# A change to a kernel

A Trainium2 kernel in raw Bass. Each change is traced through the code before it is run; then its result is given, and at the end why.

## The inputs

From the reference program:

~~~python
kernel_name = 'mk_recurrent_d1_jaxref_r8_9edaf7'
_drawn_inputs = setup_inputs
def setup_inputs(seed: int=0):
    np.random.seed(seed)
    _w = jnp.asarray
    def _L0_attn_setup():
        import jax, jax.numpy as jnp
        import numpy as np
        import math
        B, S, D = (1, 256, 512)
        H, KV, HD = (32, 8, 128)
        GROUPS = H // KV
        SYS_LEN, IMG_LEN = (35, 72)
        ENH, SUP = (1.5, 0.5)
        ROPE_BASE = 10000.0
        def _rope_cos_sin(seq_len, dtype):
            inv_freq = 1.0 / ROPE_BASE ** (jnp.arange(0, HD, 2, dtype=jnp.float32) / HD)
            pos = jnp.arange(seq_len, dtype=jnp.float32)
            freqs = pos[:, None] * inv_freq[None, :]
            emb = jnp.concatenate([freqs, freqs], axis=-1)
            return (jnp.cos(emb).astype(dtype), jnp.sin(emb).astype(dtype))
        def _rotate_half(x):
            x1, x2 = (x[..., :HD // 2], x[..., HD // 2:])
            return jnp.concatenate([-x2, x1], axis=-1)
        key = jax.random.key(seed)
        ks = jax.random.split(key, 5)
        scale = 0.02
        return {'hidden_states': jax.random.normal(ks[0], (B, S, D), dtype=jnp.float32), 'wq': jax.random.normal(ks[1], (H * HD, D), dtype=jnp.float32) * scale, 'wk': jax.random.normal(ks[2], (KV * HD, D), dtype=jnp.float32) * scale, 'wv': jax.random.normal(ks[3], (KV * HD, D), dtype=jnp.float32) * scale, 'wo': jax.random.normal(ks[4], (D, H * HD), dtype=jnp.float32) * scale}
    _L0_attn_in = _L0_attn_setup()
    def _L0_ffn_setup():
        import jax, jax.numpy as jnp
        import numpy as np
        LORA_SCALE = 16.0 / jnp.sqrt(16.0)
        TOP_K = 2
        key = jax.random.key(seed)
        k1, k2, k3, k4 = jax.random.split(key, 4)
        B_, S, D, O, E, R = (4, 256, 512, 512, 4, 16)
        x = jax.random.normal(k1, (B_, S, D), dtype=jnp.float32)
        router_w = jax.random.normal(k2, (E, D), dtype=jnp.float32) * 0.02
        A = jax.random.normal(k3, (E, R, D), dtype=jnp.float32) * 0.02
        B = jax.random.normal(k4, (O,), dtype=jnp.float32)
        B = jax.random.normal(k4, (E, O, R), dtype=jnp.float32) * 0.02
        return {'x': x, 'router_w': router_w, 'A': A, 'B': B}
    _L0_ffn_in = _L0_ffn_setup()
    _d = {'L0_attn_hidden_states': _L0_attn_in['hidden_states'], 'L0_attn_wq': _L0_attn_in['wq'], 'L0_attn_wk': _L0_attn_in['wk'], 'L0_attn_wv': _L0_attn_in['wv'], 'L0_attn_wo': _L0_attn_in['wo'], 'L0_ffn_router_w': _L0_ffn_in['router_w'], 'L0_ffn_A': _L0_ffn_in['A'], 'L0_ffn_B': _L0_ffn_in['B']}
    _x0 = _d['L0_attn_hidden_states']
    _d['L0_attn_hidden_states'] = jax.random.normal(jax.random.fold_in(jax.random.key(seed), 1), (8, 256, 512), dtype=_x0.dtype)
    del _x0
    return _d
def setup_inputs(seed=0):
    import zlib
    import numpy as np
    out = dict(_drawn_inputs(seed))
    spreads = {}
    factors = {'L0_attn_wq': 8.0,
     'L0_attn_wk': 8.0,
     'L0_attn_wv': 8.0,
     'L0_attn_wo': 8.0,
     'L0_ffn_router_w': 8.0,
     'L0_ffn_A': 8.0,
     'L0_ffn_B': 8.0}
    for name, (base, spread) in spreads.items():
        noise = np.random.default_rng([zlib.crc32(name.encode()), seed]).standard_normal(out[name].shape)
        drawn = base * np.exp(spread * noise) if base else spread * noise
        out[name] = jnp.asarray(drawn.astype(out[name].dtype))
    for name, factor in factors.items():
        out[name] = (out[name] * factor).astype(out[name].dtype)
    return out
~~~

## The kernel

This version passes the check below. Parts that the changes do not touch are left out, as marked.

~~~python
from contextlib import ExitStack
import numpy as np
import concourse.bass as bass
from concourse import mybir
F32 = mybir.dt.float32
F32R = mybir.dt.float32r
ALU = mybir.AluOpType
ACT = mybir.ActivationFunctionType
AX = mybir.AxisListType
P = 128
BATCHES, SEQ, DM = 8, 256, 512
HEADS, KV_HEADS, HD = 32, 8, 128
GROUP = HEADS // KV_HEADS
EXPERTS, RANK = 4, 16
LORA_SCALE = 16.0 / 16.0 ** 0.5
SYS_LEN, IMG_LEN, ENHANCE, SUPPRESS = 35, 72, 1.5, 0.5
ROPE_BASE = 10000.0
EPS = 1e-5
TOKENS = BATCHES * SEQ
TILES = TOKENS // P
BLOCK = 2 * SEQ
BLOCKS = TOKENS // BLOCK
BLOCK_TILES = BLOCK // P
UNITS = KV_HEADS * BLOCKS
ITEMS = 4 * UNITS
DC = DM // P
ROWS = P + SEQ
MASKED = 3.0e38
WK, WQ, WV, WO = 0, 1, 5, 6
CHUNKS = 10
AR = EXPERTS * RANK + EXPERTS
T_COSQ, T_SINQ, T_COSK, T_SINK, T_MASK, T_RATIO, T_IDENT = 0, 256, 512, 768, 1024, 1280, 1408
T_COLS = 1536
K, H0, H1, H2, H3 = range(5)
KINDS = ["k", "h0", "h1", "h2", "h3"]
BUF = {K: 0, H0: 1, H1: 0, H2: 1, H3: 1}
V, VT0, VT1 = 5, 6, 7
def build(nc, x, w_seq, a_r, b_t, tables, out):
    g_dram = nc.dram_tensor("gate_scratch", (TILES, P, DM), F32).ap()
# ... lines 40 to 42 left out
    with ctx:
        def sb(name, shape, dt=F32, scope=ctx):
            return scope.enter_context(nc.sbuf_tensor(name, shape, dt))
        def pb(name, shape):
            return ctx.enter_context(nc.psum_tensor(name, shape, F32))
        def sem(name):
            return ctx.enter_context(nc.semaphore(name))
# ... lines 50 to 55 left out
        AR_END = TILES * DM - ffn_bytes // 4 + DC * AR
# ... lines 57 to 67 left out
        bT = sb("bT", [EXPERTS * RANK, DM], F32, ffn_scope)
        gm_T = sb("gm_T", [EXPERTS * RANK, BLOCK], F32, ffn_scope)
        silu = sb("silu", [P, 2, DM], F32, ffn_scope)
        ffn_scope.close()
        y_sum = sb("y_sum", [P, TILES, DM])
        w_hi = sb("w_hi", [P, CHUNKS, 512], F32R)
        w_lo = sb("w_lo", [P, CHUNKS, 512], F32R)
# ... lines 75 to 91 left out
        stats = sb("stats", [P, BLOCK_TILES, 6])
        meanvar = sb("meanvar", [P, TILES, 2])
        rstd = sb("rstd", [P, TILES])
        minus_half = sb("minus_half", [P, TILES])
        attn_hi = sb("attn_hi", [P, GROUP, BLOCK], F32R)
        attn_lo = sb("attn_lo", [P, GROUP, BLOCK], F32R)
# ... lines 98 to 106 left out
        landing = [raw[:, 0, :], raw[:, 1, :], v_T[:, :], probs[:, :, :].rearrange("p h k -> p (h k)")[:, 0:512]]
        first_banks = [t_ps[:, 0, :], t_ps[:, 1, :], pv_ps[:, :], o_ps[:, :]]
        tables_in = sem("tables_in")
        x_in = [sem(f"x_in{b}") for b in range(BLOCKS)]
        x0_in = [sem(f"x0_in{t}") for t in range(BLOCK_TILES)]
        ar_in = sem("ar_in")
        bT_in = sem("bT_in")
        stat_done = sem("stat_done")
        aggr_done = sem("aggr_done")
# ... lines 116 to 118 left out
        norm_done = sem("norm_done")
        xpose_done = sem("xpose_done")
        xhi_done = sem("xhi_done")
        xlo_done = sem("xlo_done")
# ... lines 123 to 158 left out
        pT_ready = sem("pT_ready")
        pv_done = sem("pv_done")
        attnhi_done = sem("attnhi_done")
        attn_ready = sem("attn_ready")
        o_done = sem("o_done")
        y_added = sem("y_added")
        y_cleared = sem("y_cleared")
        xg_in = sem("xg_in")
        y_gated = sem("y_gated")
        y_final = sem("y_final")
        out_done = sem("out_done")
        X_FIRST = 2 * BLOCK_TILES
        steps = [("x", t) for t in range(X_FIRST, TILES)]
        for b in range(BLOCKS):
            steps += [("ar", b), ("mt", b)]
        steps += [("route", 0), ("route", 1)]
        for b in range(BLOCKS):
            steps += [("gt", b)] + [("d", BLOCK_TILES * b + t) for t in range(BLOCK_TILES)]
        places = [(0, 0, 3)] + [(0, j, p) for j in (1, 2) for p in (0, 1, 3)]
        places += [(0, 3, 0), (0, 3, 1), (0, 3, 3)]
        places += [(1, 0, 0), (1, 0, 1), (1, 0, 3), (1, 1, 0), (1, 1, 3), (1, 2, 1), (1, 2, 3), (1, 3, 2), (1, 3, 3)]
        for u in range(2, BLOCKS):
            places += [(u, j, p) for j in range(4) for p in ((0, 1, 3), (0, 3), (1, 3), (0, 1, 3))[j]]
        side_plan, through_ps = {}, 0
        for place, (what, i) in zip(places, steps):
            side_plan[place] = (what, i, through_ps)
            through_ps += what != "route"
        assert len(places) >= len(steps)
        SIDE_X = TILES - X_FIRST
        def side_uses(u, j, p):
            return sum(1 for at, (what, _, _) in side_plan.items() if at < (u, j, p) and what != "route")
        def wait_side(eng, uses):
            if uses > SIDE_X:
                eng.wait_ge(side_out, uses - SIDE_X)
            elif uses:
                eng.wait_ge(xlo_done, X_FIRST + uses)
        silu_at = {i: before + 1 - SIDE_X for what, i, before in side_plan.values() if what == "d"}
        def side_at(u, j, p):
            return side_plan.get((u, j, p)) if isinstance(u, int) else None
        block = ctx.enter_context(nc.Block())
        FINAL = UNITS - BLOCKS
        LAST = UNITS - 1
        def slots(eng, u):
            return {c: (4 * u + c if isinstance(u, int) else eng.snap(4 * u + c)) for c in range(-4, 6)}
        def units(eng, u):
            return [u + c if isinstance(u, int) or c == 0 else eng.snap(u + c) for c in range(3)]
        def is_unit(u, n):
            return isinstance(u, int) and u == n
        def value(eng, v):
            return v if isinstance(v, int) else eng.snap(v)
        @block.sync
        def _(sp):
            for t in range(BLOCK_TILES):
                sp.dma_start(x_sb[:, t, :], x_t[t, :, :]).then_inc(x0_in[t], 16)
            for c in range(len(landing)):
                sp.dma_start(landing[c], w_seq[c, :, :]).then_inc(raw_in[c % 2], 16)
            for b in range(1, BLOCKS):
                sp.dma_start(x_sb[:, BLOCK_TILES * b:BLOCK_TILES * (b + 1), :],
                             x_t[BLOCK_TILES * b:BLOCK_TILES * (b + 1), :, :].rearrange("t p d -> p t d"))\
                  .then_inc(x_in[b], 16)
            for c in range(len(landing), WO + 2):
                before = c - len(landing) if c < WO else c - 2
                sp.wait_ge(w_ready[before], 1)
                sp.dma_start(raw[:, c % 2, :], w_seq[c, :, :]).then_inc(raw_in[c % 2], 16)
            sp.wait_ge(xpose_done, -(-AR_END // DM))
            sp.dma_start(ar_raw[:, :, :], a_r).then_inc(ar_in, 16)
            sp.wait_ge(xpose_done, TILES)
            sp.dma_start(bT[:, :], b_t).then_inc(bT_in, 16)
            def load_chunk(g, c):
                before = (c - 2) % CHUNKS
                sp.wait_ge(w_ready[before], value(sp, g + 1 if c >= 2 else g))
                sp.dma_start(raw[:, c % 2, :], w_seq[value(sp, g * CHUNKS + c), :, :]).then_inc(raw_in[c % 2], 16)
            with sp.Fori(0, KV_HEADS - 1) as g:
                for c in range(WO + 2, CHUNKS):
                    load_chunk(g, c)
                g_next = sp.snap(g + 1)
                for c in range(WO + 2):
                    load_chunk(g_next, c)
            for c in range(WO + 2, CHUNKS):
                load_chunk(KV_HEADS - 1, c)
            for r in range(2):
                sp.wait_ge(gate_out[r], 16 * TILES // 2)
            for c in range(CHUNKS - 2, CHUNKS):
                sp.wait_ge(w_ready[c], KV_HEADS)
            with sp.Fori(0, TILES) as t:
                sp.dma_start(raw[:, 0, :], x_t[t, :, :]).then_inc(xg_in, 16)
                sp.dma_start(raw[:, 1, :], g_dram[t, :, :]).then_inc(xg_in, 16)
                sp.wait_ge(y_final, value(sp, t + 1))
                sp.dma_start(out_t[t, :, :], y_sum[:, t, :]).then_inc(out_done, 16)
            sp.wait_ge(out_done, 16 * TILES)
        @block.gpsimd
        def _(pool):
            nc.gpsimd.memset(minus_half[:, :], -0.5).then_inc(half_done, 1)
            nc.gpsimd.memset(zero[:, :], 0.0).then_inc(zero_done, 1)
            pool.wait_ge(half_done, 1)
            pool.wait_ge(zero_done, 1)
            def inverse_std(b):
                s = slice(BLOCK_TILES * b, BLOCK_TILES * (b + 1))
                pool.wait_ge(vareps_done, b + 1)
                nc.gpsimd.tensor_tensor(rstd[:, s], meanvar[:, s, 1], minus_half[:, s], ALU.pow).then_inc(rstd_done, 1)
            def split(g, c):
                r = c % 2
                pool.wait_ge(raw_in[r], value(pool, 16 * (CHUNKS // 2 * g + c // 2 + 1)))
                nc.gpsimd.tensor_tensor(w_hi[:, c, :], raw[:, r, :], zero[:, 0:1].to_broadcast([P, 512]),
                                        ALU.add).then_inc(whi_done, 1)
                pool.wait_ge(whi_done, value(pool, CHUNKS * g + c + 1))
                nc.gpsimd.tensor_tensor(w_lo[:, c, :], raw[:, r, :], w_hi[:, c, :].bitcast(F32),
                                        ALU.subtract).then_inc(w_ready[c], 1)
            def sin_product(kind, count):
                s = T_SINK if kind == K else T_SINQ
                v = rot[:, BUF[kind], :].rearrange("p (b t) -> p b t", b=2)
                pool.wait_ge(rot_done[kind], count)
                nc.gpsimd.tensor_tensor(v, v, tab[:, s:s + SEQ].unsqueeze(1).to_broadcast([P, 2, SEQ]),
                                        ALU.mult).then_inc(sin_done[kind], 1)
            def first_low(c):
                src = landing[c] if c < len(landing) else raw[:, c % 2, :]
                pool.wait_ge(whi_done, c + 1)
                nc.gpsimd.tensor_tensor(w_lo[:, c, :], src, w_hi[:, c, :].bitcast(F32), ALU.subtract)\
                    .then_inc(w_ready[c], 1)
            inverse_std(0)
            for c in range(WQ + 2):
                first_low(c)
            inverse_std(1)
            first_low(WQ + 2)
            pool.wait_ge(tables_in, 16)
            sin_product(K, 1)
            sin_product(H0, 1)
            first_low(WQ + 3)
            sin_product(H1, 1)
            first_low(WV)
            sin_product(H2, 1)
            inverse_std(2)
            inverse_std(3)
            def group(g, g_next):
                u0 = value(pool, 4 * g)
                for i in range(BLOCKS):
                    last = g_next is None and i == BLOCKS - 1
                    own = value(pool, u0 + i + 1)
                    ahead = None if last else value(pool, u0 + i + 2)
                    for j in range(4):
                        if j == 0:
                            sin_product(H3, own)
                        if i == 0 and j == 2:
                            pool.wait_ge(proj_done[VT1], own)
                            split(g, WO)
                            split(g, WO + 1)
                        if j > 0 and not last:
                            sin_product((K, H0)[j - 1] if j < 3 else H1, ahead)
                        if i == 0 and j == 2:
                            split(g, WO + 2)
                            split(g, WO + 3)
                        if j == 3 and not last:
                            sin_product(H2, ahead)
                        if g_next is None:
                            continue
                        used = value(pool, 4 * g + 4) if (i, j) in ((2, 2), (2, 3), (3, 0), (3, 1), (3, 2)) else None
                        if (i, j) == (2, 2):
                            pool.wait_ge(proj_done[K], used)
                            split(g_next, WK)
                        elif (i, j) in ((2, 3), (3, 0), (3, 1)):
                            h = {(2, 3): 0, (3, 0): 1, (3, 1): 2}[i, j]
                            pool.wait_ge(proj_done[H0 + h], used)
                            split(g_next, WQ + h)
                        elif (i, j) == (3, 2):
                            pool.wait_ge(proj_done[H3], used)
                            split(g_next, WQ + 3)
                            pool.wait_ge(proj_done[V], used)
                            split(g_next, WV)
            with pool.Fori(0, KV_HEADS - 1) as g:
                group(g, pool.snap(g + 1))
            group(KV_HEADS - 1, None)
        def three_pass(dst, w, x0):
            for c in range(DC):
                for n, (a, x) in enumerate(((0, xT_hi), (0, xT_lo), (1, xT_hi))):
                    mm = nc.tensor.matmul(dst, w(a, c), x[:, c, bass.ds(x0, BLOCK)], start=(c == 0 and n == 0),
                                          stop=(c == DC - 1 and n == 2))
            return mm
        def turn_x(t, bank):
            nc.tensor.wait_ge(norm_done, t + 1)
            for c in range(DC):
                mm = nc.tensor.transpose(bank[:, c * P:(c + 1) * P], x_sb[:, t, c * P:(c + 1) * P], ident)
            return mm.then_inc(xpose_done, 1)
        def pe_side(u, j, p):
            side = side_at(u, j, p)
            if side is None:
                return
            pe = nc.tensor
# ... lines 346 to 353 left out
            if what == "x":
                pe.wait_ge(norm_done, i + 1)
                for c in range(DC):
                    mm = nc.tensor.transpose(o_ps[:, c * P:(c + 1) * P], x_sb[:, i, c * P:(c + 1) * P], ident)
                mm.then_inc(xpose_done, 1)
            elif what == "ar":
                if i == 0:
                    pe.wait_ge(ar_done, 1)
                    pe.wait_ge(xlo_done, TILES)
                three_pass(o_ps[0:AR, :], lambda w, c: (ar_hi, ar_lo)[w][:, c, :], BLOCK * i).then_inc(side_ps, 1)
            elif what == "mt":
# ... lines 365 to 368 left out
            elif what == "gt":
                if i == 0:
                    pe.wait_ge(gm_done, 1)
                    pe.wait_ge(bT_in, 16)
                for t in range(BLOCK_TILES):
                    mm = nc.tensor.transpose(o_ps[0:EXPERTS * RANK, t * P:(t + 1) * P],
                                             mid[:, t0 + t, 0:EXPERTS * RANK], ident)
                mm.then_inc(side_ps, 1)
            else:
                t = i % BLOCK_TILES
                nc.tensor.matmul(o_ps[:, :], gm_T[:, t * P:(t + 1) * P], bT[:, :], start=True, stop=True)\
                    .then_inc(side_ps, 1)
        def project(kind, bank, chunk, x0, weights):
            nc.tensor.wait_ge(w_ready[chunk], weights)
            three_pass(bank[:, :], lambda w, c: (w_hi, w_lo)[w][:, chunk, c * P:(c + 1) * P], x0)\
                .then_inc(proj_done[kind], 1)
        def scores(b, hp):
            k0, k1 = slice(SEQ * b, SEQ * b + P), slice(SEQ * b, SEQ * b + SEQ)
            for h in range(2):
                head = 2 * hp + h
                nc.tensor.matmul(s_ps[:, h, 0:2 * P].rearrange("p (s k) -> p s k", s=2), q_hi[:, head, k0],
                                 k_parts[:, :, k0], start=True, stop=False)
                nc.tensor.matmul(s_ps[:, h, 0:P], q_lo[:, head, k0], k_hi[:, k0], start=False, stop=True)
                late = slice(SEQ * b + P, SEQ * b + SEQ)
                for n, (a, k) in enumerate(((q_hi, k_hi), (q_hi, k_lo), (q_lo, k_hi))):
                    mm = nc.tensor.matmul(s_ps[:, h, 2 * P:], a[:, head, late], k[:, k1], start=(n == 0), stop=(n == 2))
            mm.then_inc(scores_done, 1)
# ... lines 396 to 408 left out
        def output_tile(at, j, first_tile=False):
            pe = nc.tensor
            b, t = ((j - 3) % 4) // 2, ((j - 3) % 4) % 2
            pe.wait_ge(attn_ready, at(-1 if t == 0 else -2))
            if not first_tile:
                pe.wait_ge(y_added, at(-3))
            rows = slice(SEQ * b + P * t, SEQ * b + P * (t + 1))
            for h in range(GROUP):
                for i, (a, w) in enumerate(((attn_hi, w_hi), (attn_hi, w_lo), (attn_lo, w_hi))):
                    mm = nc.tensor.matmul(o_ps[:, :], a[:, h, rows], w[:, WO + h, :], start=(h == 0 and i == 0),
                                          stop=(h == GROUP - 1 and i == 2))
            mm.then_inc(o_done, 1)
        def pe_unit(u):
            pe = nc.tensor
            first, last = is_unit(u, 0), is_unit(u, LAST)
            c0, c1, c2 = units(pe, u)
            n4 = slots(pe, u)
            x_own = value(pe, (u % BLOCKS) * BLOCK)
            x_next = value(pe, ((u + 1) % BLOCKS) * BLOCK)
            w_own = value(pe, u // BLOCKS + 1)
            w_next = value(pe, (u + 1) // BLOCKS + 1)
            for j in range(4):
                n = n4[j]
                def tile_out():
                    if first and j < 3:
                        return
                    if j == 3:
                        for h in range(GROUP):
                            pe.wait_ge(w_ready[WO + h], w_own)
                    if isinstance(u, int) and u < BLOCKS:
                        wait_side(pe, side_uses(u, j, 2 if j != 2 else 0))
                    output_tile(lambda c: n4[j + c], j, first_tile=first)
                if j == 2:
                    tile_out()
                pe_side(u, j, 0)
                if j == 0:
                    pe.wait_ge(cos_done[H2], c1)
                    pe.wait_ge(cos_done[H1], c1)
                    project(H3, bank_a, WQ + 3, x_own, w_own)
                    pe_side(u, j, 1)
                    project(V, bank_b, WV, x_own, w_own)
                elif j in (1, 2):
# ... lines 451 to 459 left out
                    if not last:
                        if j == 1:
                            if isinstance(u, int) and u < BLOCKS - 1:
                                pe.wait_ge(xlo_done, BLOCK_TILES * (u + 2))
                            project(K, bank_b, WK, x_next, w_next)
                        else:
                            pe.wait_ge(cos_done[K], c2)
                            project(H0, bank_b, WQ, x_next, w_next)
                    pe_side(u, j, 1)
                elif not last:
                    pe.wait_ge(v_ready[1], c1)
                    project(H1, bank_a, WQ + 1, x_next, w_next)
                    pe_side(u, j, 1)
                    pe.wait_ge(cos_done[H0], c2)
                    project(H2, bank_b, WQ + 2, x_next, w_next)
                if j != 2:
                    tile_out()
                if not (first and j == 0):
                    prob_value(lambda c: n4[j + c], j, v_count=c1 if j > 0 else c0, first_items=first and j == 1)
                pe_side(u, j, 2)
                pe.wait_ge(probs_ready, n4[j + 1])
                if not (first and j == 0):
                    pe.wait_ge(pT_ready, n)
                for h in range(2):
# ... lines 484 to 499 left out
        def _(pe):
            pe.wait_ge(tables_in, 16)
            for t in range(BLOCK_TILES):
                turn_x(t, first_banks[t])
            pe.wait_ge(xlo_done, BLOCK_TILES)
            project(K, bank_b, WK, 0, 1)
            project(H0, bank_a, WQ, 0, 1)
            pe.wait_ge(cos_done[K], 1)
            project(H1, bank_b, WQ + 1, 0, 1)
            pe.wait_ge(cos_done[H0], 1)
            project(H2, bank_a, WQ + 2, 0, 1)
            for t in range(BLOCK_TILES, 2 * BLOCK_TILES):
                turn_x(t, first_banks[t % BLOCK_TILES])
            for kind in (K, H0, H1):
                pe.wait_ge(q_ready[kind], 1)
            scores(0, 0)
            for u in range(BLOCKS):
                pe_unit(u)
            with pe.Fori(BLOCKS, LAST) as u:
                pe_unit(u)
            pe_unit(LAST)
            n = 4 * UNITS
            for m in range(n, n + 3):
                output_tile(lambda c: m + c, m % 4)
                if m == n:
                    prob_value(lambda c: m + c, 0, v_count=UNITS)
        def x_high(t, bank):
            nc.scalar.wait_ge(xpose_done, t + 1)
            nc.scalar.activation(xT_hi[:, :, t * P:(t + 1) * P], bank.rearrange("p (c t) -> p c t", c=DC),
                                 ACT.Copy).then_inc(xhi_done, 1)
        def store_silu(t):
            nc.scalar.wait_ge(side_out, silu_at[t])
            nc.scalar.dma_start(g_dram[t, :, :], silu[:, t % 2, :]).then_inc(gate_out[t % 2], 16)
        def act_side(u, j, p):
            side = side_at(u, j, p)
            if side is None:
                return
            act = nc.scalar
            what, i, before = side
            if what == "x":
                x_high(i, o_ps[:, :])
            elif what == "ar":
                act.wait_ge(side_ps, before + 1 - SIDE_X)
                nc.scalar.activation(mid_T[:, :], o_ps[0:AR, :], ACT.Copy).then_inc(side_out, 1)
            elif what == "route" and i == 1:
                act.wait_ge(gate_shift, 1)
                nc.scalar.activation(gate[:, :, :], gate[:, :, :], ACT.Exp).then_inc(gate_exp, 1)
            elif what == "gt":
                act.wait_ge(side_ps, before + 1 - SIDE_X)
                nc.scalar.activation(gm_T[:, :], o_ps[0:EXPERTS * RANK, :], ACT.Copy).then_inc(side_out, 1)
            elif what == "d":
                if i >= 1:
                    store_silu(i - 1)
                act.wait_ge(side_ps, before + 1 - SIDE_X)
                if i >= 2:
                    act.wait_ge(gate_out[i % 2], 16 * (i // 2))
                nc.scalar.activation(silu[:, i % 2, :], o_ps[:, :], ACT.Tanh).then_inc(tanh_done, 1)
        def swap_halves(kind, bank, count, before, before_count):
            act = nc.scalar
            act.wait_ge(proj_done[kind], count)
            if before is not None:
                act.wait_ge(sum_done[before], before_count)
            r = rot[:, BUF[kind], :]
            half = HD // 2
            nc.scalar.activation(r[0:half, :], bank[half:HD, :], ACT.Copy)
            nc.scalar.activation(r[half:HD, :], bank[0:half, :], ACT.Copy).then_inc(rot_done[kind], 1)
        def q_high(kind, count, used):
            act = nc.scalar
            act.wait_ge(sum_done[kind], count)
            if used is not None:
                act.wait_ge(scores_done, used)
            nc.scalar.activation(q_hi[:, kind - H0, :], cosx[:, BUF[kind], :], ACT.Copy).then_inc(qhi_done[kind], 1)
        def k_high(b, count, used):
            act = nc.scalar
            act.wait_ge(sum_done[K], count)
            if used is not None:
                act.wait_ge(scores_done, used)
            s = slice(SEQ * b, SEQ * (b + 1))
            nc.scalar.activation(k_hi[:, s], k_full[:, s], ACT.Copy).then_inc((qhi_done[K], khi1_done)[b], 1)
        def v_high(b, count, used):
            act = nc.scalar
            act.wait_ge(proj_done[VT0 + b], count)
            if used is not None:
                act.wait_ge(pv_done, used)
            nc.scalar.activation(v_hi[:, 2 * b:2 * b + 2, :], bank_a[:, 0:SEQ].rearrange("p (k d) -> p k d", k=2),
                                 ACT.Copy).then_inc(vhi_done[b], 1)
        def attn_high(n, j, old=None):
            act = nc.scalar
            i = (j - 1) % 4
            act.wait_ge(pv_done, n)
            if old is not None:
                act.wait_ge(o_done, old)
            nc.scalar.activation(attn_hi[:, 2 * (i % 2):2 * (i % 2) + 2, SEQ * (i // 2):SEQ * (i // 2 + 1)],
                                 pv_ps[:, :].rearrange("p (h q) -> p h q", h=2), ACT.Copy).then_inc(attnhi_done, 1)
        def act_unit(u):
            act = nc.scalar
            first, last = is_unit(u, 0), is_unit(u, LAST)
            c0, c1, c2 = units(act, u)
            n4 = slots(act, u)
            for j in range(4):
                n = n4[j]
                act.wait_ge(scores_done, n4[j + 1])
                if first and j == 0:
                    act.wait_ge(w_ready[WQ + 2], 1)
                else:
                    act.wait_ge(pT_ps, n)
                nc.scalar.activation(probs[:, :, 0:P], s_ps[:, :, P:2 * P], ACT.Copy).then_inc(hilo_done, 1)
                act_side(u, j, 0)
                if j == 0:
                    q_high(H2, c1, None if first else n4[0])
                    swap_halves(H3, bank_a, c1, H2, c1)
                    act_side(u, j, 1)
                elif j == 1:
                    v_high(0, c1, None if first else n4[-2])
                elif j == 2 and not last:
                    k_high(0, c2, n4[2])
# ... lines 616 to 628 left out
                if j == 0:
                    act.wait_ge(proj_done[V], c1)
                    if not first:
                        act.wait_ge(proj_done[VT1], c0)
                    nc.scalar.activation(v_T[:, :], bank_b[:, :], ACT.Copy).then_inc(vT_done, 1)
                    q_high(H3, c1, None if first else n4[0])
                elif j == 1 and not last:
                    swap_halves(K, bank_b, c2, H1, c1)
                    act_side(u, j, 1)
                elif j == 2:
                    v_high(1, c1, None if first else n4[0])
                    if not last:
                        swap_halves(H0, bank_b, c2, H3, c1)
                        act_side(u, j, 1)
                elif j == 3 and not last:
                    swap_halves(H2, bank_b, c2, H0, c2)
                    q_high(H1, c2, n4[3])
                if not (first and j == 0):
                    attn_high(n, j, None if first else n4[(-3, -2, -2, 0)[j]])
                act_side(u, j, 2)
                act.wait_ge(pT_ps, n4[j + 1])
                if not (first and j == 0):
                    act.wait_ge(pv_done, n)
                nc.scalar.activation(pT_hi[:, :, :], t_ps[:, :, 0:ROWS], ACT.Copy).then_inc(pThi_done, 1)
                act_side(u, j, 3)
                if isinstance(u, int) and (u, j) == (BLOCKS - 1, 3):
                    store_silu(TILES - 1)
        @block.scalar
        def _(act):
            nc.scalar.dma_start(tab[:, :], tables).then_inc(tables_in, 16)
            def first_high(c):
                src = landing[c] if c < len(landing) else raw[:, c % 2, :]
                nc.scalar.activation(w_hi[:, c, :], src, ACT.Copy).then_inc(whi_done, 1)
            for i in range(2):
                act.wait_ge(raw_in[i], 32)
            for c in range(WQ + 2):
                first_high(c)
            for t in range(BLOCK_TILES):
                x_high(t, first_banks[t])
            first_high(WQ + 2)
            swap_halves(K, bank_b, 1, None, None)
            act.wait_ge(raw_in[0], 48)
            first_high(WQ + 3)
            swap_halves(H0, bank_a, 1, None, None)
            k_high(0, 1, None)
            act.wait_ge(raw_in[1], 48)
            first_high(WV)
            q_high(H0, 1, None)
            swap_halves(H1, bank_b, 1, K, 1)
            q_high(H1, 1, None)
            swap_halves(H2, bank_a, 1, H0, 1)
            for t in range(BLOCK_TILES, 2 * BLOCK_TILES):
                x_high(t, first_banks[t % BLOCK_TILES])
            k_high(1, 1, None)
            for u in range(BLOCKS):
                act_unit(u)
            with act.Fori(BLOCKS, LAST) as u:
                act_unit(u)
            act_unit(LAST)
            attn_high(4 * UNITS, 0)
        def statistics(b):
            dve = nc.vector
            if b:
                dve.wait_ge(x_in[b], 16)
            s = slice(BLOCK_TILES * b, BLOCK_TILES * (b + 1))
            for i in range(BLOCK_TILES):
                if b == 0:
                    dve.wait_ge(x0_in[i], 16)
                ins = nc.vector.bn_stats(stats[:, i, :], x_sb[:, BLOCK_TILES * b + i, :])
            ins.then_inc(stat_done, 1)
            dve.wait_ge(stat_done, b + 1)
            for i in range(BLOCK_TILES):
                ins = nc.vector.bn_aggr(meanvar[:, BLOCK_TILES * b + i, :], stats[:, i, :])
            ins.then_inc(aggr_done, 1)
            dve.wait_ge(aggr_done, b + 1)
            nc.vector.tensor_scalar(meanvar[:, s, 1], meanvar[:, s, 1], EPS, None, ALU.add).then_inc(vareps_done, 1)
        def normalise(b):
            nc.vector.wait_ge(rstd_done, b + 1)
            for t in range(BLOCK_TILES * b, BLOCK_TILES * (b + 1)):
                nc.vector.tensor_scalar(x_sb[:, t, :], x_sb[:, t, :], meanvar[:, t, 0:1], rstd[:, t:t + 1],
                                        ALU.subtract, ALU.mult).then_inc(norm_done, 1)
        def x_low(t, bank):
            s = slice(t * P, (t + 1) * P)
            nc.vector.wait_ge(xhi_done, t + 1)
            return nc.vector.tensor_tensor(xT_lo[:, :, s], bank.rearrange("p (c t) -> p c t", c=DC),
                                           xT_hi[:, :, s].bitcast(F32), ALU.subtract).then_inc(xlo_done, 1)
        def split_ar():
            dve = nc.vector
            dve.wait_ge(ar_in, 16)
            nc.vector.tensor_copy(ar_hi[:, :, :], ar_raw[:, :, :]).then_inc(arhi_done, 1)
            dve.wait_ge(arhi_done, 1)
            nc.vector.tensor_tensor(ar_lo[:, :, :], ar_raw[:, :, :], ar_hi[:, :, :].bitcast(F32), ALU.subtract)\
                .then_inc(ar_done, 1)
        def dve_side(u, j, p):
            side = side_at(u, j, p)
            if side is None:
                return
            dve = nc.vector
            what, i, before = side
            if what == "x":
                x_low(i, o_ps[:, :])
            elif what == "mt":
                dve.wait_ge(side_ps, before + 1 - SIDE_X)
                nc.vector.tensor_copy(mid[:, BLOCK_TILES * i:BLOCK_TILES * (i + 1), :],
                                      o_ps[:, 0:BLOCK_TILES * AR].rearrange("p (t r) -> p t r", r=AR))\
                    .then_inc(side_out, 1)
            elif what == "route":
                dve.wait_ge(side_out, before - SIDE_X)
                (route_choose, route_weigh)[i]()
            elif what == "d":
                dve.wait_ge(tanh_done, i + 1)
                nc.vector.scalar_tensor_tensor(out=silu[:, i % 2, :], in0=silu[:, i % 2, :], scalar=1.0,
                                               in1=o_ps[:, :], op0=ALU.add, op1=ALU.mult).then_inc(side_out, 1)
        wide = lambda v: v.unsqueeze(2).to_broadcast([P, TILES, EXPERTS])
        gate_steps = [0]
        def link(ins):
            gate_steps[0] += 1
            ins.then_inc(gate_step, 1)
            nc.vector.wait_ge(gate_step, gate_steps[0])
# ... lines 748 to 771 left out
        def route_weigh():
            tt, ts = nc.vector.tensor_tensor, nc.vector.tensor_scalar
            nc.vector.wait_ge(gate_exp, 1)
            link(tt(gate[:, :, :], gate[:, :, :], keep[:, :, :], ALU.mult))
            link(nc.vector.tensor_reduce(gsum[:, :], gate[:, :, :], AX.X, ALU.add))
            link(nc.vector.reciprocal(gsum[:, :], gsum[:, :]))
            link(ts(gsum[:, :], gsum[:, :], LORA_SCALE / 2, None, ALU.mult))
            link(tt(gate[:, :, :], gate[:, :, :], wide(gsum[:, :]), ALU.mult))
            for e in range(EXPERTS):
                m = mid[:, :, RANK * e:RANK * (e + 1)]
                ins = tt(m, m, gate[:, :, e].unsqueeze(2).to_broadcast([P, TILES, RANK]), ALU.mult)
            ins.then_inc(gm_done, 1)
        def cos_product(kind, bank, count, old=None, old_count=None):
            s = T_COSK if kind == K else T_COSQ
            if old is not None:
                nc.vector.wait_ge(q_ready[old], old_count)
            nc.vector.wait_ge(rot_done[kind], count)
            nc.vector.tensor_tensor(cosx[:, BUF[kind], :].rearrange("p (b t) -> p b t", b=2),
                                    bank[:, :].rearrange("p (b t) -> p b t", b=2),
                                    tab[:, s:s + SEQ].unsqueeze(1).to_broadcast([P, 2, SEQ]),
                                    ALU.mult).then_inc(cos_done[kind], 1)
        def rotate(kind, count):
            nc.vector.wait_ge(sin_done[kind], count)
            nc.vector.wait_ge(cos_done[kind], count)
            dst = k_full[:, :] if kind == K else cosx[:, BUF[kind], :]
            nc.vector.tensor_tensor(dst, cosx[:, BUF[kind], :], rot[:, BUF[kind], :], ALU.add)\
                .then_inc(sum_done[kind], 1)
        def q_low(kind, count):
            nc.vector.wait_ge(qhi_done[kind], count)
            h = kind - H0
            nc.vector.tensor_tensor(q_lo[:, h, :], cosx[:, BUF[kind], :], q_hi[:, h, :].bitcast(F32), ALU.subtract)\
                .then_inc(q_ready[kind], 1)
        def k_low(b, count):
            nc.vector.wait_ge((qhi_done[K], khi1_done)[b], count)
            s = slice(SEQ * b, SEQ * (b + 1))
            nc.vector.tensor_tensor(k_lo[:, s], k_full[:, s], k_hi[:, s].bitcast(F32), ALU.subtract)\
                .then_inc((q_ready[K], k1_ready)[b], 1)
        def v_low(b, count):
            nc.vector.wait_ge(vhi_done[b], count)
            nc.vector.tensor_tensor(v_lo[:, 2 * b:2 * b + 2, :], bank_a[:, 0:SEQ].rearrange("p (k d) -> p k d", k=2),
                                    v_hi[:, 2 * b:2 * b + 2, :].bitcast(F32), ALU.subtract).then_inc(v_ready[b], 1)
        def attn_low(n, j):
            i = (j - 1) % 4
            nc.vector.wait_ge(attnhi_done, n)
            s = (slice(None), slice(2 * (i % 2), 2 * (i % 2) + 2), slice(SEQ * (i // 2), SEQ * (i // 2 + 1)))
            nc.vector.tensor_tensor(attn_lo[s], pv_ps[:, :].rearrange("p (h q) -> p h q", h=2),
                                    attn_hi[s].bitcast(F32), ALU.subtract).then_inc(attn_ready, 1)
        def turned_low(n):
            nc.vector.wait_ge(pThi_done, n)
            nc.vector.tensor_tensor(pT_lo[:, :, :], t_ps[:, :, 0:ROWS], pT_hi[:, :, :].bitcast(F32),
                                    ALU.subtract).then_inc(pT_ready, 1)
# ... lines 823 to 837 left out
        def dve_unit(u, final_from=4):
            dve = nc.vector
            first, last = is_unit(u, 0), is_unit(u, LAST)
            c0, c1, c2 = units(dve, u)
            n4 = slots(dve, u)
            tiles = [value(dve, (4 * u + (j + TILES - 3)) % TILES) for j in range(4)]
            for j in range(4):
                n = n4[j]
                def tile_in():
                    if not (first and j < 3):
                        add_tile(lambda c: n4[j + c], tiles[j], n4[j] - 3 - 4 * FINAL if j >= final_from else None,
                                 start=isinstance(u, int) and u < BLOCKS)
                if not (first and j <= 1):
                    attn_low(n4[j - 1], j - 1)
                dve.wait_ge(hilo_done, n4[j + 1])
                early = probs[:, :, 0:P]
                nc.vector.tensor_tensor(early, s_ps[:, :, 0:P], early, ALU.add).then_inc(early_done, 1)
                def masked(h, qt):
                    s = slice(P * qt, P * qt + P * (qt + 1))
                    i = 2 * h + qt
                    return nc.vector.tensor_tensor_reduce(
                        out=probs[:, h, s], in0=(probs[:, h, 0:P], s_ps[:, h, 2 * P:])[qt],
                        in1=tab[:, T_MASK + P * (1 - qt):T_MASK + SEQ], scale=1.0, scalar=MASKED,
                        op0=ALU.add, op1=ALU.min, accum_out=row_min[:, i:i + 1])
                masked(0, 1)
                dve.wait_ge(early_done, n4[j + 1])
                nc.vector.tensor_tensor(early, early, tab[:, T_RATIO:T_RATIO + P].unsqueeze(1).to_broadcast([P, 2, P]),
                                        ALU.mult).then_inc(ratio_done, 1)
                masked(1, 1)
                dve.wait_ge(tables_in, 16)
                dve.wait_ge(ratio_done, n4[j + 1])
                masked(0, 0)
                ins = masked(1, 0)
                ins.then_inc(masked_done, 1)
                dve_side(u, j, 0)
                if j == 0:
                    q_low(H2, c1)
                elif j == 2 and not last:
                    k_low(0, c2)
                elif j == 3 and not last:
                    q_low(H0, c2)
                if not (first and j == 0):
                    turned_low(n)
                if j == 1:
                    v_low(0, c1)
                elif j == 0:
                    if first:
                        statistics(3)
                    cos_product(H3, bank_a, c1, H2, c1)
                    dve_side(u, j, 1)
                    rotate(H3, c1)
                elif j == 3 and not last:
                    k_low(1, c2)
                    cos_product(H1, bank_a, c2)
                    dve_side(u, j, 1)
                    rotate(H1, c2)
                dve.wait_ge(exp_done, n4[j + 1])
                nc.vector.reciprocal(row_inv[:, :], row_sum[:, :]).then_inc(inv_done, 1)
                dve.wait_ge(inv_done, n4[j + 1])
                for h in range(2):
                    for qt in range(2):
                        s = probs[:, h, P * qt:P * qt + P * (qt + 1)]
                        i = 2 * h + qt
                        ins = nc.vector.tensor_scalar(s, s, row_inv[:, i:i + 1], None, ALU.mult)
                ins.then_inc(probs_ready, 1)
                if j == 0:
                    q_low(H3, c1)
                    if first:
                        normalise(2)
                elif j == 1:
                    if not last:
                        cos_product(K, bank_b, c2, H1, c1)
                        dve_side(u, j, 1)
                        rotate(K, c2)
                    if first:
                        normalise(3)
                elif j == 2:
                    tile_in()
                    v_low(1, c1)
                    if not last:
                        cos_product(H0, bank_b, c2, H3, c1)
                        dve_side(u, j, 1)
                        rotate(H0, c2)
                elif not last:
                    cos_product(H2, bank_b, c2, H0, c2)
                    q_low(H1, c2)
                    rotate(H2, c2)
                if j != 2:
                    tile_in()
                dve_side(u, j, 2)
                dve_side(u, j, 3)
                if first and j == 2:
                    split_ar()
        @block.vector
        def _(dve):
            statistics(0)
            normalise(0)
            for t in range(BLOCK_TILES):
                x_low(t, first_banks[t])
            statistics(1)
            cos_product(K, bank_b, 1)
            normalise(1)
            cos_product(H0, bank_a, 1)
            rotate(K, 1)
            rotate(H0, 1)
            k_low(0, 1)
            q_low(H0, 1)
            cos_product(H1, bank_b, 1)
            rotate(H1, 1)
            q_low(H1, 1)
            cos_product(H2, bank_a, 1)
            rotate(H2, 1)
            for t in range(BLOCK_TILES, 2 * BLOCK_TILES):
                x_low(t, first_banks[t % BLOCK_TILES])
            k_low(1, 1)
            statistics(2)
            for u in range(BLOCKS):
                dve_unit(u)
            for i in range(2):
                dve.wait_ge(gate_out[i], 16 * TILES // 2)
            nc.vector.memset(y_sum[:, TILES - 3:TILES, :], 0.0).then_inc(y_cleared, 1)
            dve.wait_ge(y_cleared, 1)
            with dve.Fori(BLOCKS, FINAL) as u:
                dve_unit(u)
            dve_unit(FINAL, final_from=3)
            with dve.Fori(FINAL + 1, LAST) as u:
                dve_unit(u, final_from=0)
            dve_unit(LAST, final_from=0)
            n = 4 * UNITS
            attn_low(n - 1, 3)
            turned_low(n)
            for n in range(n, n + 3):
                if n == 4 * UNITS:
                    attn_low(n, 0)
                add_tile(lambda c: n + c, (n - 3) % TILES, n - 3 - 4 * FINAL)
def kernel(**inputs):
    import concourse.bacc as bacc
    from concourse.bass_utils import run_bass_kernel_spmd
    f32 = np.float32
    x = np.ascontiguousarray(inputs["L0_attn_hidden_states"]).reshape(TOKENS, DM)
    turn = lambda w: np.asarray(w).reshape(KV_HEADS, -1, HD, DC, P).transpose(0, 1, 4, 3, 2).reshape(KV_HEADS, -1, P, 512)
    wo = np.asarray(inputs["L0_attn_wo"]).T.reshape(KV_HEADS, GROUP, HD, DM)
    w_seq = np.ascontiguousarray(np.concatenate(
        [turn(inputs["L0_attn_wk"]), turn(inputs["L0_attn_wq"]), turn(inputs["L0_attn_wv"]), wo], axis=1)
        .reshape(KV_HEADS * CHUNKS, P, 512))
    ar = np.concatenate([np.asarray(inputs["L0_ffn_A"]).reshape(EXPERTS * RANK, DM),
                         np.asarray(inputs["L0_ffn_router_w"])], axis=0)
    a_r = np.ascontiguousarray(ar.reshape(AR, DC, P).transpose(2, 1, 0))
    b_t = np.ascontiguousarray(np.asarray(inputs["L0_ffn_B"]).transpose(0, 2, 1).reshape(EXPERTS * RANK, DM))
    inv_freq = (f32(1.0) / f32(ROPE_BASE) ** (np.arange(0, HD, 2, dtype=f32) / f32(HD))).astype(f32)
    pos = np.arange(SEQ)
# ... lines 989 to 996 left out
    tables = np.concatenate([cos, sin, cos * fold, sin * fold, mask, ratio, np.eye(P)], axis=1).astype(f32)
    arrays = {"x": x, "w_seq": w_seq, "a_r": a_r, "b_t": b_t, "tables": np.ascontiguousarray(tables)}
    nc = bacc.Bacc("TRN2", target_bir_lowering=False, num_devices=1)
    args = [nc.dram_tensor(name, a.shape, mybir.dt.from_np(a.dtype), kind="ExternalInput").ap()
            for name, a in arrays.items()]
    out = nc.dram_tensor("out", (TOKENS, DM), F32, kind="ExternalOutput").ap()
# ... lines 1003 to 1006 left out
~~~

## The check

Each version is built for the chip and then run in the instruction-level simulator with its race detector on. The run must end, and the outputs must be finite and agree with the reference within bounds. A version can fail by a data race, a semaphore race, a deadlock, NaN or inf, wrong values, a read of memory that it has not written, or a refusal by the build. The simulator fills memory that was never written with NaN and refuses most reads of bytes that still belong to an earlier tile. The race detector takes semaphore waits and drains, with what follows from them, as order. Queue order serves between TensorE's matmuls and transposes, except in the row-tile case below; on another engine it does not order a compute instruction's write after an earlier compute instruction's read, whatever the distance. It also counts as data races, when nothing orders them, two engines on one PSUM bank and 32-partition quadrant, reads included; two matmuls from different row tiles of one tiling mode into one bank and quadrant; and two Pool instructions in which different Q7 cores both read or both write the same 16 partitions, the cores being counted from each operand's start partition. A wait on an engine's compute instruction covers its earlier compute instructions. Most reads of SBUF or PSUM bytes last written under another tensor's name are refused, padding included.

## Change 1, to the kernel above

~~~diff
--- before.py
+++ after.py
@@ -174,11 +174,11 @@
         steps += [("route", 0), ("route", 1)]
         for b in range(BLOCKS):
             steps += [("gt", b)] + [("d", BLOCK_TILES * b + t) for t in range(BLOCK_TILES)]
-        places = [(0, 0, 3)] + [(0, j, p) for j in (1, 2) for p in (0, 1, 3)]
-        places += [(0, 3, 0), (0, 3, 1), (0, 3, 3)]
-        places += [(1, 0, 0), (1, 0, 1), (1, 0, 3), (1, 1, 0), (1, 1, 3), (1, 2, 1), (1, 2, 3), (1, 3, 2), (1, 3, 3)]
-        for u in range(2, BLOCKS):
-            places += [(u, j, p) for j in range(4) for p in ((0, 1, 3), (0, 3), (1, 3), (0, 1, 3))[j]]
+        places = [(0, 1, 3)] + [(0, j, p) for j in (2, 3) for p in (0, 1, 3)]
+        places += [(1, j, p) for j in range(4) for p in ((0, 1, 3), (0, 3), (1, 3), (0, 1, 3))[j]]
+        places += [(2, 0, 2), (2, 0, 3), (2, 1, 0), (2, 1, 2), (2, 1, 3), (2, 2, 1), (2, 2, 3)]
+        places += [(2, 3, p) for p in range(4)] + [(3, 0, p) for p in range(4)]
+        places += [(3, 1, 0), (3, 1, 3), (3, 2, 1), (3, 2, 3), (3, 3, 0), (3, 3, 1)]
         side_plan, through_ps = {}, 0
         for place, (what, i) in zip(places, steps):
             side_plan[place] = (what, i, through_ps)
@@ -287,8 +287,6 @@
             sin_product(H1, 1)
             first_low(WV)
             sin_product(H2, 1)
-            inverse_std(2)
-            inverse_std(3)
             def group(g, g_next):
                 u0 = value(pool, 4 * g)
                 for i in range(BLOCKS):
@@ -298,6 +296,8 @@
                     for j in range(4):
                         if j == 0:
                             sin_product(H3, own)
+                        if is_unit(g, 0) and i == 0 and j < 2:
+                            inverse_std(2 + j)
                         if i == 0 and j == 2:
                             pool.wait_ge(proj_done[VT1], own)
                             split(g, WO)
@@ -324,7 +324,8 @@
                             split(g_next, WQ + 3)
                             pool.wait_ge(proj_done[V], used)
                             split(g_next, WV)
-            with pool.Fori(0, KV_HEADS - 1) as g:
+            group(0, 1)
+            with pool.Fori(1, KV_HEADS - 1) as g:
                 group(g, pool.snap(g + 1))
             group(KV_HEADS - 1, None)
         def three_pass(dst, w, x0):
@@ -659,13 +660,14 @@
             def first_high(c):
                 src = landing[c] if c < len(landing) else raw[:, c % 2, :]
                 nc.scalar.activation(w_hi[:, c, :], src, ACT.Copy).then_inc(whi_done, 1)
+            x_high(0, first_banks[0])
             for i in range(2):
                 act.wait_ge(raw_in[i], 32)
-            for c in range(WQ + 2):
+            first_high(WK)
+            for t in range(1, BLOCK_TILES):
+                x_high(t, first_banks[t])
+            for c in range(WQ, WQ + 3):
                 first_high(c)
-            for t in range(BLOCK_TILES):
-                x_high(t, first_banks[t])
-            first_high(WQ + 2)
             swap_halves(K, bank_b, 1, None, None)
             act.wait_ge(raw_in[0], 48)
             first_high(WQ + 3)
@@ -872,6 +874,9 @@
                 dve_side(u, j, 0)
                 if j == 0:
                     q_low(H2, c1)
+                    if first:
+                        for t in range(BLOCK_TILES, 2 * BLOCK_TILES):
+                            x_low(t, first_banks[t % BLOCK_TILES])
                 elif j == 2 and not last:
                     k_low(0, c2)
                 elif j == 3 and not last:
@@ -881,8 +886,6 @@
                 if j == 1:
                     v_low(0, c1)
                 elif j == 0:
-                    if first:
-                        statistics(3)
                     cos_product(H3, bank_a, c1, H2, c1)
                     dve_side(u, j, 1)
                     rotate(H3, c1)
@@ -903,16 +906,20 @@
                 if j == 0:
                     q_low(H3, c1)
                     if first:
-                        normalise(2)
+                        k_low(1, 1)
+                        statistics(2)
                 elif j == 1:
                     if not last:
                         cos_product(K, bank_b, c2, H1, c1)
                         dve_side(u, j, 1)
                         rotate(K, c2)
                     if first:
-                        normalise(3)
+                        normalise(2)
+                        statistics(3)
                 elif j == 2:
                     tile_in()
+                    if first:
+                        normalise(3)
                     v_low(1, c1)
                     if not last:
                         cos_product(H0, bank_b, c2, H3, c1)
@@ -926,7 +933,7 @@
                     tile_in()
                 dve_side(u, j, 2)
                 dve_side(u, j, 3)
-                if first and j == 2:
+                if first and j == 3:
                     split_ar()
         @block.vector
         def _(dve):
@@ -947,10 +954,6 @@
             q_low(H1, 1)
             cos_product(H2, bank_a, 1)
             rotate(H2, 1)
-            for t in range(BLOCK_TILES, 2 * BLOCK_TILES):
-                x_low(t, first_banks[t % BLOCK_TILES])
-            k_low(1, 1)
-            statistics(2)
             for u in range(BLOCKS):
                 dve_unit(u)
             for i in range(2):
~~~

### Trace

1. Hunks in order.
 - `places`: side work moves to new (unit, j, p) slots. It touches o_ps, x_sb, the FFN buffers, `side_ps` and `side_out`.
 - Pool preamble: `inverse_std(2)` and `inverse_std(3)` go.
 - Pool `group`: `inverse_std(2 + j)` enters for group 0, i = 0, j = 0 and 1. It touches rstd, `vareps_done` and `rstd_done`.
 - Pool driver: group 0 is peeled and the loop runs from 1.
 - ACT preamble: `x_high(0..3)` and `first_high` change order. It touches xT_hi, w_hi, `xhi_done` and `whi_done`.
 - DVE unit 0: `x_low(4..7)` enters at j = 0. `statistics(3)` leaves j = 0. `k_low(1, 1)` and `statistics(2)` enter late in j = 0, `normalise(2)` and `statistics(3)` late in j = 1, and `normalise(3)` in j = 2. `split_ar` moves from j = 2 to j = 3.
 - DVE preamble: `x_low(4..7)`, `k_low(1, 1)` and `statistics(2)` go.

2. Places. Steps: 8 x, 8 ar/mt, 2 route, 4·5 = 20 gt/d, so 38. New places: 1 + 6 + 10 + 7 + 4 + 4 + 6 = 38, so the assert holds with nothing spare. First: (0,1,3) is x8. Middle: (1,0,0) is x15, (1,0,1) ar0, (1,3,3) route0, (2,0,2) route1, (2,0,3) gt0. Last: (3,1,3) gt3, (3,3,1) d15. The list ascends, as `side_uses` needs.

3. Does a projection outrun its x tiles? `pe.wait_ge(xlo_done, BLOCK_TILES * (u + 2))` asks for 8 at (0,1), 12 at (1,1) and 16 at (2,1). Tiles 4..7 finish in DVE j = 0, tile 11 at (0,2,3), tile 15 at (1,0,0). All precede their wait in PE order, so no cycle arises there.

4. Does ACT use every side point that was picked? `act_side` at j = 3, p = 1 would stand in partly left-out lines, so it is not settled for x13 at (0,3,1). The passing plan also puts an x step at (0,3,1), so that point exists for ACT. Points with p = 2 and p = 3 are printed for ACT and DVE.

5. ACT preamble. `first_high` still increments `whi_done` in chunk order WK, WQ, WQ+1, WQ+2, so `pool.wait_ge(whi_done, c + 1)` keeps its meaning. `x_high(0)` waits `xpose_done` 1, which needs `normalise(0)`, hence `inverse_std(0)`, which Pool issues before any `first_low`. The `raw_in` waits still precede the first landing read. This part runs.

6. Late `x_low(4..7)`. Its banks are t_ps 0 and 1, pv_ps and o_ps. PE next writes t_ps in unit 0 only after `pe.wait_ge(probs_ready, n4[j + 1])`, value 1. DVE gives that increment after the four `x_low` calls, and a wait on a compute instruction covers earlier compute instructions of its engine. x8 in o_ps at (0,1,3) and the pv_ps use from j = 1 come later still on PE. No bank race.

7. Late `k_low(1, 1)`. It reads k_full, which `rotate(K, 2)` overwrites in j = 1. Queue order alone would not order that write after the read. `nc.vector.wait_ge(cos_done[kind], count)` in `rotate` waits on a DVE `cos_product` issued after `k_low`, and that covers it.

8. `split_ar` at j = 3. It follows x14's `x_low` on DVE, so its wait on `ar_in` stands behind more transposes than before. SP issues the load after `xpose_done` reaches the ceiling of AR_END/DM. The lines sizing the FFN buffers are left out. ar0 at (1,0,1) waits `ar_done` afterwards, in order.

9. The Pool and DVE orders of unit 0, side by side. Is there a cycle through `vareps_done`? Pool preamble ends with `sin_product(H2, 1)`. `group(0, 1)` has g = 0, u0 = 0, own = 1, ahead = 2 at i = 0.
 - j = 0: `sin_product(H3, 1)`, then `inverse_std(2)`, which waits `vareps_done >= 3`.
 - j = 1: `inverse_std(3)`, which waits `vareps_done >= 4`, and only then `sin_product(K, 2)`.
 DVE has passed `statistics(0)` and `statistics(1)`, so the count is 2.
 - j = 0: `rotate(H3, 1)` needs `sin_done[H3] >= 1`, which Pool has issued before `inverse_std(2)`. Then come `q_low(H3, 1)`, `k_low(1, 1)` and `statistics(2)`, count 3. Pool passes `inverse_std(2)`.
 So j = 0 closes without a cycle.

10. j = 1 on DVE. With u = 0, `units` gives c0 = 0, c1 = 1, c2 = 2. The added lines sit below
 `cos_product(K, bank_b, c2, H1, c1)`, `dve_side(u, j, 1)`, `rotate(K, c2)`,
 then `if first: normalise(2); statistics(3)`. `rotate(K, 2)` begins with `nc.vector.wait_ge(sin_done[kind], count)`, so it needs `sin_done[K] >= 2`. The increments of `sin_done[K]` are those of Pool's `sin_product(K, ...)`: the preamble's gives 1, and the next is `sin_product(K, ahead)` with ahead = 2, in group 0, j = 1.

11. Is that second increment issued in time? In Pool's j = 1 the text order is: `if is_unit(g, 0) and i == 0 and j < 2: inverse_std(2 + j)`, the j == 2 split, then `if j > 0 and not last: sin_product((K, H0)[j - 1] ...)`. `is_unit(0, 0)` is true. So Pool stands at `pool.wait_ge(vareps_done, 4)` with `sin_product(K, 2)` behind it in the same stream.

12. Can `vareps_done` reach 4 otherwise? It is raised only at the end of `statistics(b)`, once per call. Calls 0, 1 and 2 give 3. The fourth, `statistics(3)`, is behind `rotate(K, 2)` in DVE's stream. Thus DVE waits on `sin_done[K] >= 2` from Pool, and Pool waits on `vareps_done >= 4` from DVE. The old order avoided this: `statistics(3)` stood in j = 0 and both `inverse_std` calls preceded `group`. No timing breaks the cycle, since the waits sit in per-engine in-order instruction streams, which the Trainium skill describes as independent programs meeting only through semaphores.

13. Remaining places. The FFN bytes under y_sum: tile 12 is added at (3,3) after d15 at (3,3,1), and PE issues d15 before that j's `output_tile`, so the last bT read would be covered. `normalise(3)` in j = 2 precedes x12 at (0,3,0). The peeled Pool loop covers g = 0, 1..6 and 7, eight groups. None of these is reached at fault.

14. Weighing. Steps 2 to 9 show no earlier race or refusal in the printed lines. The Pool–DVE cycle in unit 0, j = 1 holds on every schedule. The run is forecast to stop there, with Pool at `vareps_done` 4 and DVE at `sin_done[K]` 2, and the other engines starving behind them.

Verdict before the run: it deadlocks (chance of passing: 3 in 100).

### Result

The version deadlocked.

~~~text
DeadlockException: Deadlock detected!
simulate(): machine quiescent with 16 timeline(s) still parked — deadlock:
  Core 0: DVE waits for PL, PL waits for DVE.
  The program has branches, so an instruction said to be still to come may never run.
  Core 0: DVE is stuck at I-3419 (EventSemaphore, just before kernel.py:799): sin_done_k (Sem158) is 1 and must be >= 2. PL I-238 (TensorTensor, kernel.py:271) would add 1, but comes 1 instruction after I-236, where PL is stuck; 10 more instructions would add to it.
  Core 0: PL is stuck at I-236 (TensorTensor, kernel.py:258): vareps_done (Sem113) is 3 and must be >= 4. DVE I-3437 (TensorScalarPtr, kernel.py:706) would add 1, but comes 14 instructions after I-3419, where DVE is stuck.
~~~

## Trying a fix

Steps 10 to 12 found it: DVE I-3419 is `rotate(K, 2)` at `sin_done_k` 1 of 2; PL I-236 is `inverse_std(3)` at `vareps_done` 3 of 4, ahead of I-238. Pool must issue `sin_product(K, ahead)` first, which leaves the late statistics in place.

~~~diff
--- before.py
+++ after.py
@@ -297,6 +297,4 @@
                         if j == 0:
                             sin_product(H3, own)
-                        if is_unit(g, 0) and i == 0 and j < 2:
-                            inverse_std(2 + j)
                         if i == 0 and j == 2:
                             pool.wait_ge(proj_done[VT1], own)
@@ -305,4 +303,6 @@
                         if j > 0 and not last:
                             sin_product((K, H0)[j - 1] if j < 3 else H1, ahead)
+                        if is_unit(g, 0) and i == 0 and j < 2:
+                            inverse_std(2 + j)
                         if i == 0 and j == 2:
                             split(g, WO + 2)
~~~

At j = 1 Pool now raises `sin_done[K]` to 2 before it waits for `vareps_done` 4, so DVE can leave `rotate(K, 2)`, run `normalise(2)` and reach `statistics(3)`. At j = 0 Pool's order is unchanged. `rstd_done` 4 still comes before `normalise(3)` needs it. The remaining risk lies in the moved side places, which the deadlock kept from running, and in the left-out waits and buffer sizes around `pe_side`. Their printed order looks sound. Chance of passing: 85 in 100.

The patched version deadlocked.

~~~text
DeadlockException: Deadlock detected!
simulate(): machine quiescent with 17 timeline(s) still parked — deadlock:
  core 0 I-251: parked on SemWait { wait: SyncWait { sync_type: semaphore, id: 131, ant_name: Some("raw_in0"), wait_mode: sem_ge_imm, wait_value: Some(80), wait_reg: None }, receive_overhead_ns: 35 }
  core 0 I-253: parked on DeviceAcquire { device: Engine { engine: Pool, component: WAIT_STAGE }, role: OTHER, parts: DeviceParts { mask: 65535, mode: 0 } }
  core 0 I-255: parked on DeviceAcquire { device: Engine { engine: Pool, component: WAIT_STAGE }, role: OTHER, parts: DeviceParts { mask: 65535, mode: 0 } }
  core 0 I-257: parked on DeviceAcquire { device: Engine { engine: Pool, component: WAIT_STAGE }, role: OTHER, parts: DeviceParts { mask: 65535, mode: 0 } }
[cut]
~~~

### A second try, on top of the first

The first fault is gone, and another that it hid now shows; the message is cut. Pool is at `raw_in0` 80. In `split(0, WO + 2)`, c = 8 gives 16·(0 + 4 + 1) = 80. SP loads chunk 8 inside its Fori, behind `sp.wait_ge(xpose_done, TILES)`. Change 1's `places` moved x15 from (0,3,0) to (1,0,0). PE gets there only after unit 0, j = 3, where DVE's `rotate(H1, 2)` needs `sin_product(H1, 2)`, which Pool has behind this split; `tile_out` also needs `w_ready[WO + 2]`. SP must load chunks 8 and 9 before it waits for the transposes. The preload loop fits: its `before = c - 2` already gives the right `w_ready`. The Fori then loads whole groups 1 to 7. Delaying the split alone would leave `tile_out` stuck.

~~~diff
--- before.py
+++ after.py
@@ -217,5 +217,5 @@
                              x_t[BLOCK_TILES * b:BLOCK_TILES * (b + 1), :, :].rearrange("t p d -> p t d"))\
                   .then_inc(x_in[b], 16)
-            for c in range(len(landing), WO + 2):
+            for c in range(len(landing), CHUNKS):
                 before = c - len(landing) if c < WO else c - 2
                 sp.wait_ge(w_ready[before], 1)
@@ -230,11 +230,7 @@
                 sp.dma_start(raw[:, c % 2, :], w_seq[value(sp, g * CHUNKS + c), :, :]).then_inc(raw_in[c % 2], 16)
             with sp.Fori(0, KV_HEADS - 1) as g:
-                for c in range(WO + 2, CHUNKS):
-                    load_chunk(g, c)
                 g_next = sp.snap(g + 1)
-                for c in range(WO + 2):
+                for c in range(CHUNKS):
                     load_chunk(g_next, c)
-            for c in range(WO + 2, CHUNKS):
-                load_chunk(KV_HEADS - 1, c)
             for r in range(2):
                 sp.wait_ge(gate_out[r], 16 * TILES // 2)
~~~

Chunks 8 and 9 now wait only for `w_ready[6]` and `w_ready[7]`, which Pool raises earlier in j = 2. The `raw_in` totals stay at five loads per ring half and group, 80 groups-and-chunks loads in all. The `a_r` load comes later but before `split_ar` at (0,3), and the bT load before gt0 at (2,0,3). A risk remains in the moved FFN places, whose buffers and bank waits are partly left out. Chance of passing: 79 in 100.

The patched version passed the check.

The run confirms that both cycles are gone in the simulator; no chip was tried. The two patches together cure both cycles, and they keep the moved places and late statistics. It gives up a little freedom: the `a_r` load now also stands behind `w_ready[7]`. The first forecast's "Their printed order looks sound" is false: x15 at (1,0,0) stood against SP's printed `xpose_done` wait. The second patch was run only on top of the first.

## Why change 1 failed

The deciding rule comes from the code and both messages: each engine runs its stream in order, so an increment behind a blocked wait never comes.

Before the change, both `inverse_std` calls preceded `group` and `statistics(3)` stood in j = 0, ahead of `rotate(K, 2)`.

The second cycle follows the same rule, with a wait on SP, the engine that issues the loads, as a link: a load that an engine needs before it can raise a count must not stand behind a wait for that count. Before the change x15 was at (0,3,0), which PE, ACT and DVE reach before `rotate(H1, 2)`, so SP could pass its wait and load chunk 8.

A chip would hang too, though this was not run: the Trainium skill's overview says that engines have their own streams and meet only through semaphores.

The trace in hindsight. Steps 9 to 12 decided the first deadlock; its message confirms both counts.

Step 4 is false where it says "The passing plan also puts an x step at (0,3,1)". Its x15 is at (0,3,0), and (0,3,1) holds ar0. ACT still serves that point, as ar0 is its work.

Step 13's three named points hold, but "None of these is reached at fault" is false as a verdict on its "Remaining places", because it passes over x15's move. The first try's run showed one point of the cycle: Pool stopped at the `raw_in` wait for chunk 8. The message is cut, so the rest is read from the code: PE's `tile_out` in j = 3 waits for `w_ready[WO + 2]`, and DVE's `rotate(H1, 2)` in j = 3 needs `sin_product(H1, 2)`, which Pool has behind that `raw_in` wait.

Step 8 is false where it says that the wait on `ar_in` "stands behind more transposes than before". Before the change x14 was at (0,2,3), just ahead of `split_ar` in j = 2, so both versions place that wait right after x14's `x_low`, with tiles 0 to 14 ahead of it.

Steps 4 and 8 rested partly on left-out lines. The first result settled that the first cycle is met; the patched version's pass bears out steps 5 to 7 in the simulator.

To carry over. When producers and side steps are moved between units, list each engine's waits in stream order and check that no awaited increment stands behind a wait that can be met only after that increment. Follow the chain through every engine, and include the waits of an engine that only issues DMAs, such as SP's wait for `xpose_done`, whose last increment moved to a later unit.
